# A change to a kernel

A Trainium2 kernel in raw Bass. Each change is traced through the code before it is run; then its result is given, and at the end why.

## The inputs

From the reference program:

~~~python
kernel_name = 'mk_xattn_seq_d2_seqx_r8_a694d0'
~~~

The reference program's inputs, by name, type and shape:

~~~text
x: float32 [16, 256, 128]
ctx_1024: float32 [16, 1601, 128]
mask_BxSxS_ik0: int32 [16, 256, 256]
mask_BxSxS2_if1: int32 [16, 256, 1601]
L0_xattn_sa_wq: float32 [128, 128]
L0_xattn_sa_bq: float32 [128]
L0_xattn_sa_wk: float32 [128, 128]
L0_xattn_sa_bk: float32 [128]
L0_xattn_sa_wv: float32 [128, 128]
L0_xattn_sa_bv: float32 [128]
L0_xattn_sa_wo: float32 [128, 128]
L0_xattn_sa_bo: float32 [128]
L0_xattn_ca_wq: float32 [128, 128]
L0_xattn_ca_bq: float32 [128]
L0_xattn_ca_wk: float32 [128, 128]
L0_xattn_ca_bk: float32 [128]
L0_xattn_ca_wv: float32 [128, 128]
L0_xattn_ca_bv: float32 [128]
L0_xattn_ca_wo: float32 [128, 128]
L0_xattn_ca_bo: float32 [128]
L0_xattn_ln1_g: float32 [128]
L0_xattn_ln1_b: float32 [128]
L0_xattn_ln2_g: float32 [128]
L0_xattn_ln2_b: float32 [128]
L0_xattn_ln3_g: float32 [128]
L0_xattn_ln3_b: float32 [128]
L0_xattn_router_w: float32 [128, 8]
L0_xattn_router_b: float32 [8]
L0_xattn_e_w1: float32 [8, 128, 512]
L0_xattn_e_b1: float32 [8, 512]
L0_xattn_e_w2: float32 [8, 512, 128]
L0_xattn_e_b2: float32 [8, 128]
L1_xattn_norm1_w: float32 [128]
L1_xattn_norm2_w: float32 [128]
L1_xattn_norm3_w: float32 [128]
L1_xattn_sa_wq: float32 [128, 128]
L1_xattn_sa_wk: float32 [128, 128]
L1_xattn_sa_wv: float32 [128, 128]
L1_xattn_sa_wo: float32 [128, 128]
L1_xattn_ca_wq: float32 [128, 128]
L1_xattn_ca_wk: float32 [128, 128]
L1_xattn_ca_wv: float32 [128, 128]
L1_xattn_ca_wo: float32 [128, 128]
L1_xattn_gate_w: float32 [8, 128]
L1_xattn_exp_w1: float32 [8, 512, 128]
L1_xattn_exp_w2: float32 [8, 128, 512]
L1_xattn_sh_w1: float32 [512, 128]
L1_xattn_sh_w2: float32 [128, 512]
~~~

## The kernel

This version passes the check below.

~~~python
from contextlib import ExitStack
import numpy as np
import concourse.bass as bass
from concourse import mybir
F32 = mybir.dt.float32
F32R = mybir.dt.float32r
BF16 = mybir.dt.bfloat16
I32 = mybir.dt.int32
U32 = mybir.dt.uint32
ALU = mybir.AluOpType
ACT = mybir.ActivationFunctionType
AX = mybir.AxisListType.X
B, S, D, SK = 16, 256, 128, 1601
H, HD = 16, 8
P = 128
QT = S // P
HG = 4
NG = H // HG
GR = HG * HD
QROWS = 3 * GR
MROW = QROWS
KROWS = QROWS + 1
VW = HD + 1
VCOLS = H * VW
VPAD = 32 - VW
CHUNK = 402
E0, E1, FF, TOPK = 8, 8, 512, 2
NF = FF // P
EPS = 1e-5
BIG = 2.0 ** 100
SCALE = float(1.0 / np.sqrt(np.float32(HD)))
PAIRS = B // 2
def spans(n, step):
    return [(a, min(step, n - a)) for a in range(0, n, step)]
class Counter:
    def __init__(self, ctx, nc, name, clock, engine, step=1, usual=0.2, latency=0.1):
        self.sem, self.step, self.value = ctx.enter_context(nc.semaphore(name)), step, 0
        self.clock, self.engine, self.usual, self.latency = clock, id(engine), usual, latency
    def after(self, instruction, us=None):
        instruction.then_inc(self.sem, self.step)
        self.value += self.step
        self.clock[self.engine] += self.usual if us is None else us
        return (self, self.value, self.clock[self.engine] + self.latency)
class Ring:
    def __init__(self, buffers):
        self.buffers = buffers
        self.restart()
    def restart(self):
        self.free = [(n, None) for n in range(len(self.buffers))]
    def take(self):
        slot, mark = self.free.pop(0)
        return slot, self.buffers[slot], mark
    def release(self, slot, mark):
        self.free.append((slot, mark))
    def next(self):
        return self.free[0][1] if self.free else None
def at(*marks):
    return max((mark[2] for mark in marks if mark is not None), default=0.0)
def alternate(*streams):
    ready = [0.0] * len(streams)
    live = list(range(len(streams)))
    while live:
        k = min(live, key=lambda n: ready[n])
        try:
            ready[k] = next(streams[k])
        except StopIteration:
            live.remove(k)
            continue
        yield min(ready[n] for n in live)
def chain(*steps):
    for one in steps:
        yield from one
def build(nc, t, out):
    with ExitStack() as ctx:
        program(ctx, nc, t, out)
def program(ctx, nc, t, out):
    pe, dve, act, pool, sp = nc.tensor, nc.vector, nc.scalar, nc.gpsimd, nc.sync
    def sb(name, shape, dtype=F32):
        return ctx.enter_context(nc.sbuf_tensor(name, shape, dtype))
    ident = sb("ident", [P, P])
    ident_b = sb("ident_b", [P, P], BF16)
    head_sel = sb("head_sel", [QROWS, HG])
    iota = sb("iota", [P, E0])
    causal_q = sb("causal_q", [P, QT, S], BF16)
    causal_k = sb("causal_k", [P, QT, S], BF16)
    w_split = sb("w_split", [P, 2, 3, NG, QROWS])
    w_key = sb("w_key", [P, 2, D])
    w_val = sb("w_val", [P, 2, 2, VCOLS])
    w_out = sb("w_out", [P, 2, 2, D])
    b_q = sb("b_q", [QROWS, 2, 3, NG])
    b_k = sb("b_k", [P, 2])
    b_val = sb("b_val", [P, 2, 2, VCOLS])
    rows = sb("rows", [P, 13, D])
    router = sb("router", [P, 2, E0])
    router_b = sb("router_b", [P, E0])
    b_hid = sb("b_hid", [P, E0, NF])
    b_eo = sb("b_eo", [E0, D])
    halves = sb("halves", [P, 2])
    context_in = Ring([sb("ctxT", [P, SK])])
    split_keys = Ring([(sb("k_hi", [P, SK], F32R), sb("k_lo", [P, SK], F32R))])
    mask_words = Ring([sb("mask_words", [P, 7 * S], I32)])
    probs = Ring([sb(f"probs{n}", [P, HG, S]) for n in range(3)])
    hidden = Ring([sb(f"hidden{n}", [P, NF, S]) for n in range(2)])
    q_diag = Ring([sb(f"q_diag{n}", [KROWS, HG, S], F32R) for n in range(3)])
    experts = Ring([sb(f"expert{n}", [P, 2, FF]) for n in range(3)])
    neg_max_row = Ring([sb(f"neg_max_row{n}", [HG, S], F32R) for n in range(3)])
    junk = sb("junk", [P, 512], BF16)
    mask_bias_q, mask_bias_k = sb("mask_bias_q", [P, QT, SK], BF16), sb("mask_bias_k", [P, 13, S], BF16)
    cross_bias = Ring([(mask_bias_q, mask_bias_k)])
    scores = Ring([ctx.enter_context(nc.psum_tensor(f"scores{n}", [P, HG, S], F32)) for n in range(2)])
    small = Ring([ctx.enter_context(nc.psum_tensor(f"small{n}", [P, 512], F32)) for n in range(3)])
    sums = Ring([ctx.enter_context(nc.psum_tensor(f"sums{n}", [P, 512], F32)) for n in range(1)])
    clock = {id(engine): 0.0 for engine in (pe, dve, act, pool, sp)}
    c_pe = Counter(ctx, nc, "c_pe", clock, pe, usual=0.3)
    c_dve = Counter(ctx, nc, "c_dve", clock, dve)
    c_act = Counter(ctx, nc, "c_act", clock, act, usual=0.45)
    c_pool = Counter(ctx, nc, "c_pool", clock, pool, usual=0.5)
    counters = [c_pe, c_dve, c_act, c_pool]
    def dma_counter(name, engine=sp, latency=2.5):
        c = Counter(ctx, nc, name, clock, engine, 16, usual=0.05, latency=latency)
        counters.append(c)
        return c
    c_ctx, c_mask, c_setup = dma_counter("c_ctx", latency=7.0), dma_counter("c_mask", latency=7.0), dma_counter("c_setup")
    c_expert = [dma_counter(f"c_expert{n}", latency=5.0) for n in range(len(experts.buffers))]
    c_maxrow = [dma_counter(f"c_maxrow{n}", act) for n in range(len(q_diag.buffers))]
    reached = {}
    def wait(engine, *marks):
        for mark in marks:
            if mark is None:
                continue
            counter, value, time = mark
            key = (id(engine), id(counter))
            if reached.get(key, 0) < value:
                engine.wait_ge(counter.sem, value)
                reached[key] = value
            clock[id(engine)] = max(clock[id(engine)], time)
    w_loads = [(ident, "ident"), (head_sel, "head_sel"), (iota, "iota"), (w_split, "w_split"), (w_key, "w_key"), (w_val, "w_val"),
               (w_out, "w_out"), (b_q, "b_q"), (b_k, "b_k"), (b_val, "b_val"), (rows, "rows"),
               (router, "router"), (router_b, "router_b"), (b_hid, "b_hid"), (b_eo, "b_eo"), (halves, "halves")]
    for tile, name in w_loads:
        loaded = c_setup.after(sp.dma_start(tile[:], t[name]))
    for n, name in enumerate(("causal_q", "causal_k")):
        loaded = c_setup.after(sp.dma_start(probs.buffers[n][:, 0:QT, :], t[name]))
    wait(dve, loaded)
    c_dve.after(dve.tensor_copy(causal_q[:], probs.buffers[0][:, 0:QT, :]))
    c_dve.after(dve.tensor_copy(causal_k[:], probs.buffers[1][:, 0:QT, :]))
    c_dve.after(dve.tensor_copy(ident_b[:], ident[:]))
    class Stream:
        def __init__(self, n):
            self.n = n
            self.x = sb(f"x{n}", [P, QT, D])
            self.xT = sb(f"xT{n}", [P, S])
            self.q = sb(f"q{n}", [QROWS, NG, S], F32R)
            self.ks = sb(f"ks{n}", [KROWS, NG, S], F32R)
            self.vs = sb(f"vs{n}", [P, QT * VCOLS + VPAD])
            self.kc = sb(f"kc{n}", [KROWS, NG, SK], F32R)
            self.vc = sb(f"vc{n}", [P, 13 * VCOLS + VPAD])
            self.o = sb(f"o{n}", [P, NG, S])
            self.tmp = sb(f"tmp{n}", [P, QT, D])
            self.tmpT = sb(f"tmpT{n}", [P, S])
            self.chunk_max = sb(f"chunk_max{n}", [P, QT * HG, 4])
            self.neg_max = sb(f"neg_max{n}", [P, QT * HG])
            self.stats = sb(f"stats{n}", [P, QT, 6])
            self.mean_var = sb(f"mean_var{n}", [P, QT, 2])
            self.rstd = sb(f"rstd{n}", [P, QT])
            self.rden = sb(f"rden{n}", [P, QT, H])
            self.lg = sb(f"lg{n}", [P, QT, E0])
            self.top = sb(f"top{n}", [P, QT, 8])
            self.idx = sb(f"idx{n}", [P, QT, 8], U32)
            self.idxf = sb(f"idxf{n}", [P, QT, 8])
            self.gate = sb(f"gate{n}", [P, QT, 4])
            self.pick = sb(f"pick{n}", [P, QT, E0])
            self.comb = sb(f"comb{n}", [P, QT, E0 + 1])
            self.mself_q = sb(f"mself_q{n}", [P, QT, S], BF16)
            self.mself_k = sb(f"mself_k{n}", [P, QT, S], BF16)
            self.c_x = dma_counter(f"c_x{n}")
            self.c_kc = dma_counter(f"c_kc{n}", latency=8.0)
            self.c_out = dma_counter(f"c_out{n}")
        def restart(self):
            self.xT_read = self.ks_read = self.vs_read = self.kc_read = self.vc_read = self.q_read = None
            self.neg_max_read = self.o_read = self.tmp_read = self.tmpT_read = self.comb_read = None
            self.x_ready = self.xT_ready = self.comb_ready = self.kc_ready = self.vc_ready = None
            self.mself_ready = self.mcross_ready = self.mself_read = None
            self.group = {}
    streams = [Stream(0), Stream(1)]
    for st in streams:
        c_dve.after(dve.memset(st.ks[MROW:KROWS].bitcast(F32), 1.0))
        c_dve.after(dve.memset(st.kc[MROW:KROWS].bitcast(F32), 1.0))
        c_dve.after(dve.memset(st.vs[:], 0.0))
        c_dve.after(dve.memset(st.vc[:], 0.0))
    def restart():
        nc.all_engine_barrier()
        for c in counters:
            sp.sem_clear(c.sem)
            c.value = 0
        nc.all_engine_barrier()
        reached.clear()
        for ring in (probs, hidden, q_diag, experts, neg_max_row, scores, small, sums, context_in, split_keys,
                     mask_words):
            ring.restart()
        for st in streams:
            st.restart()
        for engine in clock:
            clock[engine] = 0.0
    restart()
    def until_free(ring):
        later = 0.0
        while not ring.free:
            later = max(later, clock[id(pe)]) + 0.5
            yield later
    def transpose_state(st, source, ready):
        yield at(ready, small.next())
        slot, ps, free = small.take()
        wait(pe, ready, free)
        for qt in range(QT):
            last = pe.transpose(ps[:, qt * P:(qt + 1) * P], source[:, qt, :], ident[:])
        st.tmp_read = turned = c_pe.after(last, 0.45)
        wait(act, turned, st.xT_read)
        st.xT_ready = c_act.after(act.activation(st.xT[:], ps[:, 0:S], ACT.Copy), 0.36)
        small.release(slot, st.xT_ready)
    def inverse_root(st, ready):
        wait(pool, ready)
        return c_pool.after(pool.tensor_tensor(st.rstd[:], st.mean_var[:, :, 1], halves[:], ALU.pow))
    def layer_norm(st, ready, gain, bias):
        wait(dve, ready)
        for qt in range(QT):
            done = c_dve.after(dve.bn_stats(st.stats[:, qt, :], st.x[:, qt, :]))
        wait(dve, done)
        for qt in range(QT):
            done = c_dve.after(dve.bn_aggr(st.mean_var[:, qt, :], st.stats[:, qt, :]))
        wait(dve, done)
        done = c_dve.after(dve.tensor_scalar(st.mean_var[:, :, 1], st.mean_var[:, :, 1], EPS, None, ALU.add))
        rooted = inverse_root(st, done)
        yield at(rooted)
        wait(dve, rooted)
        for qt in range(QT):
            done = c_dve.after(dve.tensor_scalar(st.x[:, qt, :], st.x[:, qt, :], st.mean_var[:, qt, 0:1],
                                                 st.rstd[:, qt:qt + 1], ALU.subtract, ALU.mult))
        wait(dve, done)
        done = c_dve.after(dve.tensor_tensor(st.x[:], st.x[:], wide(rows[:, gain, :], QT), ALU.mult))
        wait(dve, done)
        st.x_ready = c_dve.after(dve.tensor_tensor(st.x[:], st.x[:], wide(rows[:, bias, :], QT), ALU.add), 0.3)
    def wide(ap, n):
        return ap.unsqueeze(1).to_broadcast([ap.shape[0], n, ap.shape[1]])
    def rms_norm(st, ready, gain):
        wait(dve, ready, st.tmp_read)
        for qt in range(QT):
            done = c_dve.after(dve.tensor_tensor_reduce(st.tmp[:, qt, :], st.x[:, qt, :], st.x[:, qt, :], 1.0 / D,
                                                        EPS, ALU.mult, ALU.add, st.mean_var[:, qt, 1:2]))
        rooted = inverse_root(st, done)
        yield at(rooted)
        wait(dve, rooted)
        for qt in range(QT):
            done = c_dve.after(dve.scalar_tensor_tensor(
                out=st.tmp[:, qt, :], in0=st.x[:, qt, :], scalar=st.rstd[:, qt:qt + 1], in1=rows[:, gain, :],
                op0=ALU.mult, op1=ALU.mult))
        st.normed = done
    def project_split(st, weight, bias, dest, lo_rows, dest_free):
        slot, ps, free = scores.take()
        wait(pe, st.xT_ready, free)
        for g in range(NG):
            last = pe.matmul(ps[0:QROWS, g, :], weight[:, g, :], st.xT[:], start=True, stop=True)
        st.xT_read = projected = c_pe.after(last, 1.8)
        wait(dve, projected, *dest_free)
        for g in range(NG):
            high = c_dve.after(dve.tensor_scalar(dest[0:QROWS, g, :], ps[0:QROWS, g, :], bias[:, g:g + 1], None,
                                                 ALU.add), 0.33)
        a, b = lo_rows
        wait(dve, high)
        for g in range(NG):
            done = c_dve.after(dve.scalar_tensor_tensor(
                out=dest[a:b, g, :], in0=ps[a:b, g, :], scalar=bias[a:b, g:g + 1],
                in1=dest[a:b, g, :].bitcast(F32), op0=ALU.add, op1=ALU.subtract), 0.33)
        scores.release(slot, done)
        return done
    def self_values(st, layer):
        slot, ps, free = small.take()
        wait(pe, st.xT_ready, free)
        for kt in range(QT):
            last = pe.matmul(ps[:, kt * VCOLS:(kt + 1) * VCOLS], st.xT[:, kt * P:(kt + 1) * P],
                             w_val[:, layer, 0, :], start=True, stop=True)
        st.xT_read = made = c_pe.after(last, 0.5)
        wait(dve, made, st.vs_read)
        n = QT * VCOLS
        done = c_dve.after(dve.tensor_tensor(st.vs[:, 0:n].rearrange("p (k v) -> p k v", k=QT),
                                             ps[:, 0:n].rearrange("p (k v) -> p k v", k=QT),
                                             wide(b_val[:, layer, 0, :], QT), ALU.add), 0.4)
        small.release(slot, done)
        return done
    def maxima(st, g, keys, keys_ready, n_keys, mask, mask_ready):
        yield from until_free(q_diag)
        slot, qd, free = q_diag.take()
        wait(pool, st.q_ready, free)
        for j in range(HG):
            built = c_pool.after(pool.tensor_scalar(qd[0:QROWS, j, :], st.q[:, g, :].bitcast(F32),
                                                    head_sel[:, j:j + 1], 1.0, ALU.mult, ALU.mult), 0.46)
        if g == NG - 1:
            st.q_read = built
        parts = [(min(k0, max(n_keys - CHUNK, 0)), min(CHUNK, n_keys)) for k0, _ in spans(n_keys, CHUNK)]
        for qt in range(QT):
            for j in range(HG):
                for c, (k0, kn) in enumerate(parts):
                    yield at(built, keys_ready, small.next())
                    pslot, ps, pfree = small.take()
                    wait(pe, built, keys_ready, pfree)
                    made = c_pe.after(pe.matmul(ps[:, 0:kn], qd[0:QROWS, j, qt * P:(qt + 1) * P],
                                                keys[0:QROWS, g, k0:k0 + kn], start=True, stop=True), 0.5 * kn / 1000)
                    wait(dve, made, mask_ready, st.neg_max_read)
                    result = st.chunk_max[:, qt * HG + j, c:c + 1]
                    if mask is None:
                        done = dve.tensor_reduce(result, ps[:, 0:kn], AX, ALU.max)
                    else:
                        done = dve.tensor_tensor_reduce(ps[:, 0:kn], ps[:, 0:kn], mask[:, qt, k0:k0 + kn], 1.0,
                                                        -3e38, ALU.add, ALU.max, result)
                    done = c_dve.after(done, 0.08 + kn / 960)
                    small.release(pslot, done)
        wait(dve, done)
        negated = c_dve.after(dve.tensor_reduce(st.neg_max[:], st.chunk_max[:, :, 0:len(parts)], AX, ALU.max,
                                                negate=True))
        yield at(negated, small.next())
        pslot, ps, pfree = small.take()
        wait(pe, negated, pfree)
        for qt in range(QT):
            last = pe.transpose(ps[0:HG, qt * P:(qt + 1) * P], st.neg_max[:, qt * HG:(qt + 1) * HG], ident[:])
        st.neg_max_read = turned = c_pe.after(last)
        rslot, row, rfree = neg_max_row.take()
        wait(act, turned, rfree)
        copied = c_act.after(act.activation(row[:], ps[0:HG, 0:S], ACT.Copy))
        small.release(pslot, copied)
        wait(act, copied)
        placed = c_maxrow[slot].after(act.dma_start(qd[MROW:KROWS, :, :].bitcast(F32), row[:].bitcast(F32)))
        neg_max_row.release(rslot, placed)
        st.group[g] = (slot, qd, placed)
    def exponentials(st, g, keys, n_keys, values, values_ready, mask):
        slot, qd, placed = st.group[g]
        yield from until_free(sums)
        oslot, acc, ofree = sums.take()
        parts = spans(n_keys, P)
        waiting = []
        def weigh():
            kt, kn, pslot, pr, expd = waiting.pop(0)
            wait(pe, expd)
            if kt == 0:
                wait(pe, ofree, values_ready)
            for j in range(HG):
                v0 = kt * VCOLS + (g * HG + j) * VW
                last = pe.matmul(acc[32 * j:32 * j + 32, 0:S], values[0:kn, v0:v0 + 32], pr[0:kn, j, :],
                                 start=kt == 0, stop=kt == len(parts) - 1)
            st.summed = c_pe.after(last, 0.52)
            probs.release(pslot, st.summed)
        for kt, (k0, kn) in enumerate(parts):
            yield at(placed, scores.next())
            sslot, ps, sfree = scores.take()
            wait(pe, placed, sfree)
            for half in range(2):
                pair = slice(2 * half, 2 * half + 2)
                last = pe.matmul(ps[0:kn, pair, :], keys[:, g, k0:k0 + kn], qd[:, pair, :], start=True,
                                 stop=mask is None)
                if mask is not None:
                    last = pe.matmul(ps[0:kn, pair, :], ident_b[0:kn, 0:kn], wide(mask[0:kn, kt, :], 2),
                                     start=False, stop=True)
            st.keys_read = made = c_pe.after(last, 0.44 if mask is None else 0.88)
            pslot, pr, pfree = probs.take()
            wait(act, made, pfree)
            expd = c_act.after(act.activation(pr[0:kn], ps[0:kn], ACT.Exp, scale=SCALE), 0.9)
            scores.release(sslot, expd)
            waiting.append((kt, kn, pslot, pr, expd))
            if len(waiting) > 1:
                yield at(waiting[0][4], ofree, values_ready)
                weigh()
        q_diag.release(slot, st.keys_read)
        yield at(expd, ofree, values_ready)
        weigh()
        wait(act, st.summed, st.o_read)
        st.o_ready = c_act.after(act.activation(st.o[:, g, :], acc[:, 0:S], ACT.Copy))
        sums.release(oslot, st.o_ready)
    def attention(st, layer, cross, keys, keys_ready, n_keys, values, values_ready, mask_q, mask_k, mask_ready,
                  bias_row, residual_ready):
        wait(pool, residual_ready)
        st.x_ready = c_pool.after(pool.tensor_tensor(st.x[:], st.x[:], wide(rows[:, bias_row, :], QT), ALU.add))
        yield from maxima(st, 0, keys, keys_ready, n_keys, mask_q, mask_ready)
        wait(pe, mask_ready)
        for g in range(NG):
            steps = [exponentials(st, g, keys, n_keys, values, values_ready, mask_k)]
            if g + 1 < NG:
                steps.append(maxima(st, g + 1, keys, keys_ready, n_keys, mask_q, mask_ready))
            yield from alternate(*steps)
        st.values_read = st.summed
        for qt in range(QT):
            yield at(st.o_ready, small.next())
            slot, ps, free = small.take()
            wait(pe, st.o_ready, free)
            for g in range(NG):
                last = pe.transpose(ps[:, g * P:(g + 1) * P], st.o[:, g, qt * P:(qt + 1) * P], ident[:])
            st.o_read = turned = c_pe.after(last, 0.9)
            by_head = ps[:].rearrange("p (h c) -> p h c", h=H)
            wait(dve, turned, st.tmp_read)
            inverted = c_dve.after(dve.reciprocal(st.rden[:, qt, :], by_head[:, :, HD]))
            wait(dve, inverted)
            done = c_dve.after(dve.tensor_tensor(
                st.tmp[:, qt, :].rearrange("p (h c) -> p h c", h=H), by_head[:, :, 0:HD],
                st.rden[:, qt, :].unsqueeze(2).to_broadcast([P, H, HD]), ALU.mult))
            small.release(slot, done)
        yield at(done, small.next())
        slot, ps, free = small.take()
        wait(pe, done, free)
        for qt in range(QT):
            last = pe.transpose(ps[:, qt * P:(qt + 1) * P], st.tmp[:, qt, :], ident[:])
        st.tmp_read = turned = c_pe.after(last)
        wait(act, turned, st.tmpT_read)
        copied = c_act.after(act.activation(st.tmpT[:], ps[:, 0:S], ACT.Copy))
        small.release(slot, copied)
        yield at(copied, small.next())
        slot, ps, free = small.take()
        wait(pe, copied, free)
        for qt in range(QT):
            last = pe.matmul(ps[:, qt * D:(qt + 1) * D], st.tmpT[:, qt * P:(qt + 1) * P],
                             w_out[:, layer, int(cross), :], start=True, stop=True)
        st.tmpT_read = made = c_pe.after(last)
        wait(dve, made, st.x_ready)
        st.x_ready = c_dve.after(dve.tensor_tensor(st.x[:].rearrange("p a d -> p (a d)"), ps[:, 0:QT * D],
                                                   st.x[:].rearrange("p a d -> p (a d)"), ALU.add))
        small.release(slot, st.x_ready)
    def self_attention(st, layer, mask_q, mask_k, mask_ready, bias_row, residual_ready):
        yield at(st.xT_ready, scores.next())
        k_done = project_split(st, w_split[:, layer, 1], b_q[:, layer, 1, :], st.ks, (GR, 2 * GR), [st.ks_read])
        yield at(scores.next())
        st.q_ready = project_split(st, w_split[:, layer, 0], b_q[:, layer, 0, :], st.q, (2 * GR, 3 * GR),
                                   [st.q_read])
        v_done = self_values(st, layer)
        yield from attention(st, layer, False, st.ks, k_done, S, st.vs, v_done, mask_q, mask_k, mask_ready,
                             bias_row, residual_ready)
        st.ks_read = st.keys_read
        st.vs_read = st.values_read
    def cross_attention(st, layer, mask_q, mask_k, mask_ready, bias_row, residual_ready):
        yield at(st.xT_ready, scores.next())
        st.q_ready = project_split(st, w_split[:, layer, 2], b_q[:, layer, 2, :], st.q, (2 * GR, 3 * GR),
                                   [st.q_read])
        yield from attention(st, layer, True, st.kc, st.kc_ready, SK, st.vc, st.vc_ready, mask_q, mask_k,
                             mask_ready, bias_row, residual_ready)
        st.kc_read = st.keys_read
        st.vc_read = st.values_read
    def context(st, layer, batch):
        yield from until_free(context_in)
        cslot, ctxT, cfree = context_in.take()
        wait(sp, cfree)
        loaded = c_ctx.after(sp.dma_start(ctxT[:], t["ctxT"][bass.ds(batch, 1)].rearrange("a p n -> (a p) n")))
        yield from until_free(split_keys)
        kslot, (k_hi, k_lo), kfree = split_keys.take()
        for k0, kn in spans(SK, CHUNK):
            yield at(loaded, kfree, small.next())
            slot, ps, free = small.take()
            wait(pe, loaded, free)
            made = c_pe.after(pe.matmul(ps[:, 0:kn], w_key[:, layer, :], ctxT[:, k0:k0 + kn], start=True,
                                        stop=True), 0.75)
            wait(dve, made, kfree)
            high = c_dve.after(dve.tensor_scalar(k_hi[:, k0:k0 + kn], ps[:, 0:kn], b_k[:, layer:layer + 1], None,
                                                 ALU.add), 0.5)
            wait(dve, high)
            low = c_dve.after(dve.scalar_tensor_tensor(
                out=k_lo[:, k0:k0 + kn], in0=ps[:, 0:kn], scalar=b_k[:, layer:layer + 1],
                in1=k_hi[:, k0:k0 + kn].bitcast(F32), op0=ALU.add, op1=ALU.subtract), 0.55)
            small.release(slot, low)
        wait(sp, low, st.kc_read)
        for g in range(NG):
            for part, source in enumerate((k_hi, k_lo, k_hi)):
                st.kc_ready = st.c_kc.after(sp.dma_start(st.kc[part * GR:(part + 1) * GR, g, :].bitcast(F32),
                                                         source[g * GR:(g + 1) * GR, :].bitcast(F32)))
        split_keys.release(kslot, st.kc_ready)
        tiles = spans(SK, P)
        for first in range(0, len(tiles), 3):
            some = tiles[first:first + 3]
            kn = some[0][1]
            yield at(loaded, small.next())
            slot, ps, free = small.take()
            wait(pe, loaded, free)
            for n, (k0, _) in enumerate(some):
                last = pe.matmul(ps[0:kn, n * VCOLS:(n + 1) * VCOLS], ctxT[:, k0:k0 + kn], w_val[:, layer, 1, :],
                                 start=True, stop=True)
            made = c_pe.after(last, 0.8)
            wait(dve, made, st.vc_read)
            w = len(some)
            st.vc_ready = c_dve.after(dve.tensor_tensor(
                st.vc[0:kn, first * VCOLS:(first + w) * VCOLS].rearrange("p (k v) -> p k v", k=w),
                ps[0:kn, 0:w * VCOLS].rearrange("p (k v) -> p k v", k=w),
                wide(b_val[0:kn, layer, 1, :], w), ALU.add), 0.55)
            small.release(slot, st.vc_ready)
        context_in.release(cslot, made)
    def mask_bias(st, source, dest, dest_free):
        k, n = dest.shape[0], dest.shape[1] * dest.shape[2]
        yield from until_free(mask_words)
        slot, words, free = mask_words.take()
        view = words[0:k, 0:n].rearrange("p (a b) -> p a b", a=dest.shape[1])
        wait(sp, free)
        loaded = c_mask.after(sp.dma_start(view, source))
        yield at(loaded)
        wait(dve, loaded, dest_free)
        done = c_dve.after(dve.tensor_scalar(dest, view, 0, -BIG, ALU.is_equal, ALU.mult), 1.0)
        mask_words.release(slot, done)
        st.masked = done
    def masks(st, batch):
        b = bass.ds(batch, 1)
        yield from mask_bias(st, t["mself"][b].rearrange("a (q p) k -> (a p) q k", p=P), st.mself_q[:],
                  st.mself_read)
        yield from mask_bias(st, t["mselfT"][b].rearrange("a (q p) k -> (a p) q k", p=P), st.mself_k[:],
                                   None)
        st.mself_ready = st.masked
        yield from until_free(cross_bias)
        _, _, masks_read = cross_bias.take()
        for qt in range(QT):
            yield at(masks_read)
            yield from mask_bias(st, t["mcross"][b, qt * P:(qt + 1) * P, :].rearrange("a p k -> p a k"),
                      mask_bias_q[:, qt:qt + 1, :], masks_read)
        full = SK // P
        for k0, kn in ((0, 6), (6, full - 6)):
            yield from mask_bias(st, t["mcrossT"][b, k0 * P:(k0 + kn) * P, :].rearrange("a (q p) k -> (a p) q k", p=P),
                      mask_bias_k[:, k0:k0 + kn, :], None)
        yield from mask_bias(st, t["mcrossT"][b, full * P:SK, :].rearrange("a p k -> p a k"),
                                    mask_bias_k[0:SK - full * P, full:full + 1, :], None)
        st.mcross_ready = st.masked
    def route(st, layer, ready):
        yield at(st.xT_ready, small.next())
        slot, ps, free = small.take()
        wait(pe, st.xT_ready, free)
        for qt in range(QT):
            last = pe.matmul(ps[:, qt * E0:(qt + 1) * E0], st.xT[:, qt * P:(qt + 1) * P], router[:, layer, :],
                             start=True, stop=True)
        made = c_pe.after(last)
        wait(dve, made)
        logits = ps[:, 0:QT * E0].rearrange("p (q e) -> p q e", q=QT)
        if layer == 0:
            done = c_dve.after(dve.tensor_tensor(st.lg[:], logits, wide(router_b[:], QT), ALU.add))
        else:
            done = c_dve.after(dve.tensor_copy(st.lg[:], logits))
        small.release(slot, done)
        if layer == 0:
            wait(dve, done)
            done = c_dve.after(dve.tensor_reduce(st.gate[:, :, 0], st.lg[:], AX, ALU.max))
            wait(dve, done)
            done = c_dve.after(dve.tensor_tensor(st.lg[:], st.lg[:],
                                                 st.gate[:, :, 0:1].to_broadcast([P, QT, E0]), ALU.subtract))
            wait(act, done)
            done = c_act.after(act.activation(st.lg[:], st.lg[:], ACT.Exp))
            yield at(done)
            wait(dve, done)
            done = c_dve.after(dve.tensor_reduce(st.gate[:, :, 0], st.lg[:], AX, ALU.add))
            wait(dve, done)
            done = c_dve.after(dve.reciprocal(st.gate[:, :, 1], st.gate[:, :, 0]))
            wait(dve, done)
            done = c_dve.after(dve.tensor_tensor(st.lg[:], st.lg[:],
                                                 st.gate[:, :, 1:2].to_broadcast([P, QT, E0]), ALU.mult))
        wait(dve, done)
        for qt in range(QT):
            done = c_dve.after(dve.max(st.top[:, qt, :], st.lg[:, qt, :]))
        wait(dve, done)
        for qt in range(QT):
            done = c_dve.after(dve.max_index(st.idx[:, qt, :], st.top[:, qt, :], st.lg[:, qt, :]))
        found = done
        done = c_dve.after(dve.tensor_tensor(st.gate[:, :, 2], st.top[:, :, 1], st.top[:, :, 0], ALU.subtract))
        wait(act, done)
        done = c_act.after(act.activation(st.gate[:, :, 2], st.gate[:, :, 2], ACT.Exp))
        wait(dve, found)
        turned = c_dve.after(dve.tensor_copy(st.idxf[:], st.idx[:]))
        yield at(done)
        wait(dve, done)
        done = c_dve.after(dve.tensor_scalar(st.gate[:, :, 3], st.gate[:, :, 2], 1.0, None, ALU.add))
        wait(dve, done)
        done = c_dve.after(dve.reciprocal(st.gate[:, :, 0], st.gate[:, :, 3]))
        wait(dve, done)
        if layer == 1:
            done = c_dve.after(dve.tensor_scalar(st.gate[:, :, 0], st.gate[:, :, 0], 0.5, None, ALU.mult))
            wait(dve, done)
        done = c_dve.after(dve.tensor_tensor(st.gate[:, :, 1], st.gate[:, :, 0], st.gate[:, :, 2], ALU.mult))
        wait(dve, done, turned, st.comb_read)
        for qt in range(QT):
            done = c_dve.after(dve.tensor_scalar(st.pick[:, qt, :], iota[:], st.idxf[:, qt, 0:1],
                                                 st.gate[:, qt, 0:1], ALU.is_equal, ALU.mult))
            done = c_dve.after(dve.tensor_scalar(st.comb[:, qt, 0:E0], iota[:], st.idxf[:, qt, 1:2],
                                                 st.gate[:, qt, 1:2], ALU.is_equal, ALU.mult))
        wait(dve, done)
        st.comb_ready = c_dve.after(dve.tensor_tensor(st.comb[:, :, 0:E0], st.comb[:, :, 0:E0], st.pick[:],
                                                      ALU.add))
    def experts_of(st, layer, residual_ready):
        count = E0 if layer == 0 else E1 + 1
        if layer == 0:
            yield at(st.comb_ready, small.next())
            slot, ps, free = small.take()
            wait(pe, st.comb_ready, free)
            for qt in range(QT):
                last = pe.transpose(ps[0:E0, qt * P:(qt + 1) * P], st.comb[:, qt, 0:E0], ident[:])
            st.comb_read = turned = c_pe.after(last)
            wait(act, turned, st.tmpT_read)
            copied = c_act.after(act.activation(st.tmpT[0:E0, :], ps[0:E0, 0:S], ACT.Copy))
            small.release(slot, copied)
            yield at(copied, small.next())
            slot, ps, free = small.take()
            wait(pe, copied, free)
            for qt in range(QT):
                last = pe.matmul(ps[:, qt * D:(qt + 1) * D], st.tmpT[0:E0, qt * P:(qt + 1) * P], b_eo[:],
                                 start=True, stop=True)
            st.tmpT_read = made = c_pe.after(last)
            wait(dve, made, residual_ready)
            flat = st.x[:].rearrange("p a d -> p (a d)")
            residual_ready = c_dve.after(dve.tensor_tensor(flat, ps[:, 0:QT * D], flat, ALU.add))
            small.release(slot, residual_ready)
        loads = []
        def load():
            eslot, weights, wfree = experts.take()
            wait(sp, wfree)
            loads.append((eslot, weights, c_expert[eslot].after(sp.dma_start(
                weights[:].rearrange("p a n -> p (a n)"), t["experts"][layer * E0 + load.e]))))
            load.e += 1
        load.e = 0
        def first(e):
            eslot, weights, loaded = loads.pop(0)
            slot, ps, free = scores.take()
            wait(pe, loaded, st.xT_ready, free)
            for f in range(NF):
                last = pe.matmul(ps[:, f, :], weights[:, 0, f * P:(f + 1) * P], st.xT[:], start=True, stop=True)
            st.xT_read = made = c_pe.after(last, 1.75)
            hslot, hid, hfree = hidden.take()
            wait(act, made, hfree)
            if layer == 0:
                for f in range(NF):
                    ready = c_act.after(act.activation(hid[:, f, :], ps[:, f, :], ACT.Gelu,
                                                       bias=b_hid[:, e, f:f + 1]), 0.36)
            else:
                ready = c_act.after(act.activation(hid[:], ps[:], ACT.Tanh, scale=0.5), 0.9)
                wait(dve, ready)
                ready = c_dve.after(dve.scalar_tensor_tensor(
                    out=hid[:].rearrange("p a b -> p (a b)"), in0=hid[:].rearrange("p a b -> p (a b)"), scalar=1.0,
                    in1=ps[:].rearrange("p a b -> p (a b)"), op0=ALU.add, op1=ALU.mult), 1.3)
            scores.release(slot, ready)
            return e, eslot, weights, hslot, hid, ready
        def second(e, eslot, weights, hslot, hid, ready):
            slot, ps, free = small.take()
            wait(pe, ready, free)
            for qt in range(QT):
                for f in range(NF):
                    last = pe.matmul(ps[:, qt * D:(qt + 1) * D], hid[:, f, qt * P:(qt + 1) * P],
                                     weights[:, 1, f * D:(f + 1) * D], start=f == 0, stop=f == NF - 1)
            made = c_pe.after(last, 1.8)
            hidden.release(hslot, made)
            experts.release(eslot, made)
            wait(dve, made, st.x_ready, residual_ready, st.comb_ready)
            for qt in range(QT):
                st.x_ready = c_dve.after(dve.scalar_tensor_tensor(
                    out=st.x[:, qt, :], in0=ps[:, qt * D:(qt + 1) * D], scalar=st.comb[:, qt, e:e + 1],
                    in1=st.x[:, qt, :], op0=ALU.mult, op1=ALU.add))
            small.release(slot, st.x_ready)
        before = None
        for e in range(count):
            if not loads:
                if before is not None:
                    yield at(before[-1], small.next())
                    second(*before)
                    before = None
                yield from until_free(experts)
                load()
            if load.e < count and experts.free:
                load()
            if not hidden.free and before is not None:
                yield at(before[-1], small.next())
                second(*before)
                before = None
            yield from until_free(hidden)
            yield at(loads[0][2], st.xT_ready, scores.next())
            if not hidden.free:
                yield from until_free(hidden)
            begun = first(e)
            if before is not None:
                yield at(before[-1], small.next())
                second(*before)
            before = begun
        yield at(before[-1], small.next())
        second(*before)
        st.comb_read = st.x_ready
    def first_layer(st, batch, prepare_context):
        b = bass.ds(batch, 1)
        loaded = st.c_x.after(sp.dma_start(st.x[:], t["x"][b].rearrange("a (q p) d -> (a p) q d", p=P)))
        yield from transpose_state(st, st.x, loaded)
        steps = [self_attention(st, 0, causal_q, causal_k, None, 0, st.xT_ready)]
        if prepare_context:
            steps.append(context(st, 0, batch))
        yield from alternate(*steps)
        yield from layer_norm(st, st.x_ready, 4, 5)
        yield from transpose_state(st, st.x, st.x_ready)
        yield from cross_attention(st, 0, None, None, None, 1, st.xT_ready)
        yield from layer_norm(st, st.x_ready, 6, 7)
        yield from transpose_state(st, st.x, st.x_ready)
        yield from route(st, 0, st.x_ready)
        yield from alternate(experts_of(st, 0, st.x_ready), context(st, 1, batch), masks(st, batch))
    def second_layer(st, batch, next_batch):
        yield from layer_norm(st, st.x_ready, 8, 9)
        yield from rms_norm(st, st.x_ready, 10)
        yield from transpose_state(st, st.tmp, st.normed)
        yield from self_attention(st, 1, st.mself_q, st.mself_k, st.mself_ready, 2, st.normed)
        yield from rms_norm(st, st.x_ready, 11)
        yield from transpose_state(st, st.tmp, st.normed)
        yield from cross_attention(st, 1, mask_bias_q, mask_bias_k, st.mcross_ready, 3, st.normed)
        cross_bias.release(0, st.keys_read)
        yield from rms_norm(st, st.x_ready, 12)
        yield from transpose_state(st, st.tmp, st.normed)
        yield from route(st, 1, st.normed)
        wait(dve, st.comb_read)
        st.comb_ready = c_dve.after(dve.memset(st.comb[:, :, E1:E1 + 1], 0.5))
        steps = [experts_of(st, 1, st.x_ready)]
        if next_batch is not None:
            steps.append(context(st, 0, next_batch))
        yield from alternate(*steps)
        yield at(st.x_ready)
        wait(sp, st.x_ready)
        stored = st.c_out.after(sp.dma_start(
            out[bass.ds(batch, 1)].rearrange("a (q p) d -> (a p) q d", p=P), st.x[:]))
        wait(sp, stored)
    def issue(*steps):
        for _ in alternate(*steps):
            pass
    odd, even = streams
    issue(first_layer(even, 0, True), context(odd, 0, 1))
    restart()
    with nc.Fori(0, PAIRS - 1) as i:
        issue(chain(first_layer(odd, i * 2 + 1, False), second_layer(odd, i * 2 + 1, i * 2 + 3)),
              chain(second_layer(even, i * 2, i * 2 + 2), first_layer(even, i * 2 + 2, False)))
        restart()
    issue(chain(first_layer(odd, B - 1, False), second_layer(odd, B - 1, None)), second_layer(even, B - 2, None))
def kernel(**inputs):
    import concourse.bacc as bacc
    from concourse.bass_utils import run_bass_kernel_spmd
    a = {k: np.asarray(v) for k, v in inputs.items()}
    f32 = np.float32
    def layer(n):
        return lambda name: a[f"L{n}_xattn_{name}"]
    l0, l1 = layer(0), layer(1)
    zero = np.zeros(D, f32)
    def values(w):
        padded = np.zeros((D, H, VW), f32)
        padded[:, :, :HD] = w.reshape(D, H, HD)
        return padded.reshape(D, VCOLS)
    def value_bias(b):
        padded = np.ones((H, VW), f32)
        padded[:, :HD] = b.reshape(H, HD)
        return np.broadcast_to(padded.reshape(1, VCOLS), (P, VCOLS))
    def thrice(w):
        return np.repeat(w.reshape(D, NG, 1, GR), 3, axis=2).reshape(D, NG, QROWS)
    def row_bias(b):
        return np.tile(b.reshape(NG, GR).T, (3, 1))
    tri = np.tril(np.ones((S, S), bool))
    causal = np.where(tri, f32(0), f32(-BIG)).astype(f32)
    def tiles(m):
        return m.reshape(QT, P, S).transpose(1, 0, 2)
    def expert(w1, w2):
        return np.concatenate([w1, w2.reshape(NF, P, D).transpose(1, 0, 2).reshape(P, NF * D)], axis=1)
    w1s = [l0("e_w1")[e] for e in range(E0)] + [l1("exp_w1")[e].T for e in range(E1)] + [l1("sh_w1").T]
    w2s = [l0("e_w2")[e] for e in range(E0)] + [l1("exp_w2")[e].T for e in range(E1)] + [l1("sh_w2").T]
    arrays = {
        "x": a["x"],
        "ctxT": a["ctx_1024"].transpose(0, 2, 1),
        "mself": a["mask_BxSxS_ik0"],
        "mselfT": a["mask_BxSxS_ik0"].transpose(0, 2, 1),
        "mcross": a["mask_BxSxS2_if1"],
        "mcrossT": a["mask_BxSxS2_if1"].transpose(0, 2, 1),
        "ident": np.eye(P, dtype=f32),
        "head_sel": np.tile(np.kron(np.eye(HG, dtype=f32), np.ones((HD, 1), f32)), (3, 1)),
        "iota": np.broadcast_to(np.arange(E0, dtype=f32), (P, E0)),
        "causal_q": tiles(causal),
        "causal_k": tiles(causal.T),
        "w_split": np.stack([
            np.stack([thrice(l0("sa_wq")), thrice(l0("sa_wk")), thrice(l0("ca_wq"))]),
            np.stack([thrice(l1("sa_wq").T), thrice(l1("sa_wk").T), thrice(l1("ca_wq").T)]),
        ]).transpose(2, 0, 1, 3, 4),
        "w_key": np.stack([l0("ca_wk"), l1("ca_wk").T], axis=1),
        "w_val": np.stack([np.stack([values(l0("sa_wv")), values(l0("ca_wv"))]),
                           np.stack([values(l1("sa_wv").T), values(l1("ca_wv").T)])]).transpose(2, 0, 1, 3),
        "w_out": np.stack([np.stack([l0("sa_wo"), l0("ca_wo")]),
                           np.stack([l1("sa_wo").T, l1("ca_wo").T])]).transpose(2, 0, 1, 3),
        "b_q": np.stack([np.stack([row_bias(l0("sa_bq")), row_bias(l0("sa_bk")), row_bias(l0("ca_bq"))]),
                         np.stack([row_bias(zero)] * 3)]).transpose(2, 0, 1, 3),
        "b_k": np.stack([l0("ca_bk"), zero], axis=1),
        "b_val": np.stack([np.stack([value_bias(l0("sa_bv")), value_bias(l0("ca_bv"))]),
                           np.stack([value_bias(zero)] * 2)]).transpose(2, 0, 1, 3),
        "rows": np.broadcast_to(np.stack([
            l0("sa_bo"), l0("ca_bo"), zero, zero, l0("ln1_g"), l0("ln1_b"), l0("ln2_g"), l0("ln2_b"), l0("ln3_g"),
            l0("ln3_b"), l1("norm1_w"), l1("norm2_w"), l1("norm3_w")]), (P, 13, D)),
        "router": np.stack([l0("router_w"), l1("gate_w").T], axis=1),
        "router_b": np.broadcast_to(l0("router_b"), (P, E0)),
        "b_hid": l0("e_b1").reshape(E0, NF, P).transpose(2, 0, 1),
        "b_eo": l0("e_b2"),
        "halves": np.full((P, 2), -0.5, f32),
        "experts": np.stack([expert(w1, w2) for w1, w2 in zip(w1s, w2s)]),
    }
    arrays = {k: np.ascontiguousarray(v) for k, v in arrays.items()}
    nc = bacc.Bacc("TRN2", target_bir_lowering=False, num_devices=1, dynamic_dma_scratch_size=1024)
    t = {k: nc.dram_tensor(f"in_{k}", v.shape, mybir.dt.from_np(v.dtype), kind="ExternalInput").ap()
         for k, v in arrays.items()}
    out = nc.dram_tensor("out_x", (B, S, D), F32, kind="ExternalOutput").ap()
    build(nc, t, out)
    r = run_bass_kernel_spmd(nc, [{f"in_{k}": v for k, v in arrays.items()}], core_ids=[0])
    return r.results[0]["out_x"]
~~~

## The check

Each version is built for the chip and then run in the instruction-level simulator with its race detector on. The run must end, and the outputs must be finite and agree with the reference within bounds. A version can fail by a data race, a semaphore race, a deadlock, NaN or inf, wrong values, a read of memory that it has not written, or a refusal by the build. The simulator fills memory that was never written with NaN and refuses most reads of bytes that still belong to an earlier tile.

## Change 1, to the kernel above

~~~diff
--- before.py
+++ after.py
@@ -137,8 +137,8 @@
     w_loads = [(ident, "ident"), (head_sel, "head_sel"), (iota, "iota"), (w_split, "w_split"), (w_key, "w_key"), (w_val, "w_val"),
                (w_out, "w_out"), (b_q, "b_q"), (b_k, "b_k"), (b_val, "b_val"), (rows, "rows"),
                (router, "router"), (router_b, "router_b"), (b_hid, "b_hid"), (b_eo, "b_eo"), (halves, "halves")]
-    for tile, name in w_loads:
-        loaded = c_setup.after(sp.dma_start(tile[:], t[name]))
+    for n, (tile, name) in enumerate(w_loads):
+        loaded = c_setup.after((sp, act)[n % 2].dma_start(tile[:], t[name]))
     for n, name in enumerate(("causal_q", "causal_k")):
         loaded = c_setup.after(sp.dma_start(probs.buffers[n][:, 0:QT, :], t[name]))
     wait(dve, loaded)
@@ -185,9 +185,9 @@
     streams = [Stream(0), Stream(1)]
     for st in streams:
         c_dve.after(dve.memset(st.ks[MROW:KROWS].bitcast(F32), 1.0))
-        c_dve.after(dve.memset(st.kc[MROW:KROWS].bitcast(F32), 1.0))
-        c_dve.after(dve.memset(st.vs[:], 0.0))
-        c_dve.after(dve.memset(st.vc[:], 0.0))
+        c_pool.after(pool.memset(st.kc[MROW:KROWS].bitcast(F32), 1.0))
+        c_dve.after(dve.memset(st.vs[:, QT * VCOLS:], 0.0))
+        c_dve.after(dve.memset(st.vc[:, 13 * VCOLS:], 0.0))
     def restart():
         nc.all_engine_barrier()
         for c in counters:
@@ -290,6 +290,7 @@
     def maxima(st, g, keys, keys_ready, n_keys, mask, mask_ready):
         yield from until_free(q_diag)
         slot, qd, free = q_diag.take()
+        yield at(st.q_ready, free)
         wait(pool, st.q_ready, free)
         for j in range(HG):
             built = c_pool.after(pool.tensor_scalar(qd[0:QROWS, j, :], st.q[:, g, :].bitcast(F32),
@@ -690,11 +691,12 @@
         yield from transpose_state(st, st.x, st.x_ready)
         yield from route(st, 0, st.x_ready)
         yield from alternate(experts_of(st, 0, st.x_ready), context(st, 1, batch), masks(st, batch))
-    def second_layer(st, batch, next_batch):
+    def second_self(st):
         yield from layer_norm(st, st.x_ready, 8, 9)
         yield from rms_norm(st, st.x_ready, 10)
         yield from transpose_state(st, st.tmp, st.normed)
         yield from self_attention(st, 1, st.mself_q, st.mself_k, st.mself_ready, 2, st.normed)
+    def second_cross(st, batch, next_batch):
         yield from rms_norm(st, st.x_ready, 11)
         yield from transpose_state(st, st.tmp, st.normed)
         yield from cross_attention(st, 1, mask_bias_q, mask_bias_k, st.mcross_ready, 3, st.normed)
@@ -717,13 +719,14 @@
         for _ in alternate(*steps):
             pass
     odd, even = streams
-    issue(first_layer(even, 0, True), context(odd, 0, 1))
+    issue(chain(first_layer(even, 0, True), second_self(even)), context(odd, 0, 1))
     restart()
     with nc.Fori(0, PAIRS - 1) as i:
-        issue(chain(first_layer(odd, i * 2 + 1, False), second_layer(odd, i * 2 + 1, i * 2 + 3)),
-              chain(second_layer(even, i * 2, i * 2 + 2), first_layer(even, i * 2 + 2, False)))
+        issue(chain(first_layer(odd, i * 2 + 1, False), second_self(odd), second_cross(odd, i * 2 + 1, i * 2 + 3)),
+              chain(second_cross(even, i * 2, i * 2 + 2), first_layer(even, i * 2 + 2, False), second_self(even)))
         restart()
-    issue(chain(first_layer(odd, B - 1, False), second_layer(odd, B - 1, None)), second_layer(even, B - 2, None))
+    issue(chain(first_layer(odd, B - 1, False), second_self(odd), second_cross(odd, B - 1, None)),
+          second_cross(even, B - 2, None))
 def kernel(**inputs):
     import concourse.bacc as bacc
     from concourse.bass_utils import run_bass_kernel_spmd
~~~

### Trace

1. Hunks in order, no judgement.
 - Hunk 1: the 16 weight loads alternate between `sp` and `act` queues; semaphore `c_setup`.
 - Hunk 2: the memset of `kc[96:97]` moves to `pool` and `c_pool`; the memsets of `vs` and `vc` shrink to columns from `QT * VCOLS` and from `13 * VCOLS`.
 - Hunk 3: `maxima` gains a yield after `q_diag.take()`.
 - Hunk 4: `second_layer` splits into `second_self` and `second_cross`.
 - Hunk 5: the even stream's `second_self` moves one segment earlier: into the prologue and to the end of the loop body.

2. Hunk 1. Can two queues sharing `c_setup` let a wait pass early? There are 16 weight loads plus 2 causal loads, 18 x 16 = 288. The only wait is `wait(dve, loaded)` at 288. The Trainium skill's DMA page warns that a shared semaphore makes an intermediate value meaningless, but a full total means everything has landed. 288 is the total of every increment, so no subset meets it. The clear comes after `nc.all_engine_barrier()`, which DVE reaches only past that wait. ACT may issue plain DMAs through HWDGE. The first ACT compute use of a loaded table comes after the barrier. This closes on the value 288.

3. Hunk 2, `kc`. `pool.memset(st.kc[MROW:KROWS].bitcast(F32), 1.0)` writes partition 96, 4 x 1601 words per stream, in SBUF, which GpSimd can write. The context DMAs write only rows 0 to 95 (`part * GR` up to 96). The first read of row 96 is `keys[:, g, k0:k0 + kn]` in `exponentials`, after `restart()` and its two barriers. No other engine touches that row. Closed.

4. Hunk 2, `vs`. Width is 2 x 144 + 23 = 311. `self_values` writes columns 0 to 287 on all 128 partitions, from two full matmuls, before `v_done`. The memset covers 288 to 310. The reads `values[0:kn, v0:v0 + 32]` have kn = 128; the largest v0 is 144 + 15 x 9 = 279, so the end is 311. For kt = 0 the tail runs to column 167, inside the written tile 1. Everything read has a writer. Closed.

5. Hunk 2, `vc`. Width is 13 x 144 + 23 = 1895. SK = 1601 = 12 x 128 + 65, so `tiles` has 13 entries, the last with kn = 65. Trips of `context`:
 - first = 0, 3, 6, 9: kn = 128, three tiles each; they write columns 0 to 1727 on 128 partitions.
 - first = 12: one tile, kn = 65; it writes `st.vc[0:65, 1728:1872]`.
 The memset now covers columns 1872 to 1894. Partitions 65 to 127 of columns 1728 to 1871 therefore have no writer at all. Before the change `dve.memset(st.vc[:], 0.0)` zeroed them.

6. Does anything read those bytes? At kt = 12, kn = 65, so `values[0:65, ...]` stays on written rows. At kt = 11, kn = 128 and v0 = 11 x 144 + h x 9 = 1584 + 9h.
 - h = 12: v0 = 1692, end 1724, below 1728.
 - h = 13: v0 = 1701, end 1733, reads columns 1728 to 1732.
 - h = 14: end 1742. h = 15: v0 = 1719, end 1751.
 All 128 partitions are contracted, so partitions 65 to 127 of columns 1728 to 1750 are read in group g = 3, j = 1, 2, 3. The simulator fills them with NaN.

7. Does the NaN stay in unused output columns? Stationary column m gives acc partition 32j + m. For h = 13 the bad columns are m = 27 to 31, for h = 15 m = 9 to 31. The head's own 9 values (m = 0 to 8) are clean at this matmul: for h = 15, 1719 + 8 = 1727. But `act.activation(st.o[:, g, :], acc[:, 0:S], ACT.Copy)` copies all 128 partitions, so NaN enters `st.o[:, 3, :]`. Then `pe.transpose(ps[:, g * P:(g + 1) * P], st.o[:, g, ...], ident[:])` consumes it. The Trainium skill's TensorE page gives a transpose as `in.T @ identity`; by that arithmetic a NaN partition times 0 spoils every output column of the group, used values included. Even a pass-through transpose leaves NaN in the PSUM results on the way.

8. When is it first met? The prologue runs `first_layer(even, 0, True)` with `cross_attention(st, 0, ...)`, which uses `st.vc`. No earlier writer exists, and later contexts write the same 65 rows. It does not depend on the schedule.

9. Hunk 3. Can the new yield, holding a slot, starve the other stream? `q_diag` has three slots. Each stream holds at most one in `exponentials` and one in `maxima`, and `exponentials` needs no further `q_diag` before `q_diag.release(slot, st.keys_read)`. If both streams hold one and one takes the third, the fourth taker spins in `until_free` while the exponentials finish. The marks in `wait(pool, st.q_ready, free)` refer to already issued instructions. `st.q` is rewritten only by the same stream after `st.q_read`. Closed.

10. Hunks 4 and 5. Prologue: even does layer 0 for batch 0, with `masks` writing `mself_q`, `mself_k` and the cross masks, then `second_self(even)` waits on `st.mself_ready` of that same segment. After `restart()`, `second_cross(even, 0, 2)` starts with `x_ready` None, ordered by the barrier. The loop at i = 0, 3, 6 ends with even at batches 2, 8, 14; the epilogue stores B - 2 = 14. Odd runs 1, 7, 13, then 15.

11. Is `cross_bias` still handed over properly? It is taken by even in the prologue and not restarted. In the loop even's `second_cross` releases it, odd's `masks` takes it, odd's `second_cross` releases it, and even's `masks` takes it for the next trip. Each taken mark was made in the same segment. `mask_words` is released before each `until_free(cross_bias)`, so no slot cycle arises. `mself` is rewritten by even only in its next `first_layer`, a barrier after its last read. Closed.

12. Ranking. The setup semaphore, the pool memset, the yield and the segment split all close. The unwritten rows 65 to 127 of `vc` at column 1728 onward are read on every schedule, first at kt = 11, g = 3 of the prologue's cross attention. The cause is a never-written read, but with such memory filled with NaN it should show as NaN in the accumulated values and then the outputs. The forecast is a NaN failure, with the uninitialised-read label as the nearest alternative.

Verdict before the run: it produces NaN or inf (chance of passing: 4 in 100).

### Result

The version read memory that it had not written, or went out of bounds.

~~~text
RuntimeError: Attempt to read data for sbuf tensor vc1 (id: 77) accessed memory that's partially uninitialized
~~~

## Trying a fix

Steps 5 and 6 found this fault. `vc1` is the even stream's `vc`, since `odd, even = streams`; its partitions 65 to 127 of tile 12 are unwritten. The memset must start at `12 * VCOLS`, one tile earlier; the narrowed `vs` has no partial tile.

~~~diff
--- before.py
+++ after.py
@@ -188,5 +188,5 @@
         c_pool.after(pool.memset(st.kc[MROW:KROWS].bitcast(F32), 1.0))
         c_dve.after(dve.memset(st.vs[:, QT * VCOLS:], 0.0))
-        c_dve.after(dve.memset(st.vc[:, 13 * VCOLS:], 0.0))
+        c_dve.after(dve.memset(st.vc[:, 12 * VCOLS:], 0.0))
     def restart():
         nc.all_engine_barrier()
~~~

The memset now writes columns 1728 to 1894 on all partitions. `context` later overwrites only rows 0 to 64 of columns 1728 to 1871, after the barriers of `restart()`, so the rest stays zero for both streams. Columns 0 to 1727 are filled completely. No count or space total changes. The remaining risk is a fault in the moved `second_self` that the early stop hid; its barriers and ring hand-overs appear sound. Chance of passing: 91 in 100.

The patched version passed the check.

The run confirms that starting the memset at `12 * VCOLS` cures the unwritten read: every byte that the tile 11 reads take from tile 12 now has a writer. It gives up nothing of the change except one tile's width of the narrowed memset. The moved `second_self`, the new yield, the two load queues and the pool memset passed together and were not tested alone; the patched version was not run on a chip.

## Why change 1 failed

The deciding rule comes from the check: a matmul's read of its operands must find only written bytes, whether or not the values it computes from them are used later. Before the change, `dve.memset(st.vc[:], 0.0)` covered these rows.

Harm on a chip is unclear. The stray columns reach only accumulator rows that `by_head` never uses, so finite stale bytes do nothing as long as the sums they enter stay finite. Stale NaN or inf bits would spoil used values if `pe.transpose` multiplies by the identity, as the Trainium skill's TensorE page describes.

The trace in hindsight. The cause was right, but the kind of failure forecast was not. Steps 5, 6 and 8 decided it.

Step 12 is false in "The forecast is a NaN failure": the simulator refused the partially uninitialized read itself, before any NaN was reported. It rested on a guess about which detector speaks first, and step 7's path through `st.o` and the transpose was never reported by the run.

The patched version keeps the two-queue loads, the pool memset, the shrunken `vs` memset, the new yield and the split segments, so the simulator accepts together what steps 2, 3, 4 and 9 to 11 closed. That pass does not settle them for a chip.

To carry over. When a full memset is shrunk, find the bytes, by partition and column, that no other write covers before they are read, such as the missing partitions of a last partial tile. Then check whether any read reaches them, such as a fixed-width read of the preceding tile that runs over. Where a matmul's read does, expect this simulator to refuse the unwritten read itself.
